# A change to a kernel

A Trainium2 kernel in raw Bass. Each change is traced through the code before it is run; then its result is given, and at the end why.

## The inputs

From the reference program:

~~~python
kernel_name = 'mk_conv_preact_d4_conv_nchw128_r4_c3ca42'
~~~

The reference program's inputs, by name, type and shape:

~~~text
x: float32 [4, 32, 16, 16]
L0_conv_w1: float32 [8, 32]
L0_conv_b1: float32 [8]
L0_conv_bn_gamma: float32 [8]
L0_conv_bn_beta: float32 [8]
L0_conv_bn_mean: float32 [8]
L0_conv_bn_var: float32 [8]
L0_conv_w2: float32 [49, 8]
L0_conv_b2: float32 [49]
L1_conv_conv1_w: float32 [32, 32, 3, 3]
L1_conv_conv1_b: float32 [32]
L1_conv_bn1_g: float32 [32]
L1_conv_bn1_b: float32 [32]
L1_conv_bn1_m: float32 [32]
L1_conv_bn1_v: float32 [32]
L1_conv_off_w: float32 [18, 32, 3, 3]
L1_conv_off_b: float32 [18]
L1_conv_dconv_w: float32 [32, 32, 3, 3]
L1_conv_dconv_b: float32 [32]
L1_conv_bn2_g: float32 [32]
L1_conv_bn2_b: float32 [32]
L1_conv_bn2_m: float32 [32]
L1_conv_bn2_v: float32 [32]
L2_conv_w_d: float32 [5, 32, 32, 1, 9]
L2_conv_w_u: float32 [5, 32, 32, 1, 9]
L2_conv_w_r: float32 [5, 32, 32, 9, 1]
L2_conv_w_l: float32 [5, 32, 32, 9, 1]
L3_conv_gn_weight: float32 [32]
L3_conv_gn_bias: float32 [32]
L3_conv_w1: float32 [64, 32]
L3_conv_b1: float32 [64]
L3_conv_w2: float32 [32, 64]
L3_conv_b2: float32 [32]
~~~

## The kernel

This version passes the check below. Parts that the changes do not touch are left out, as marked.

~~~python
from contextlib import ExitStack
import concourse.bass as bass
from concourse import mybir
F32 = mybir.dt.float32
BF16 = mybir.dt.bfloat16
ALU = mybir.AluOpType
ACT = mybir.ActivationFunctionType
AX = mybir.AxisListType
B, C, H, W = 4, 32, 16, 16
P = B * C
HW = H * W
Q = 32
RANK = 8
K7 = 7
FILTERS = RANK + 1
HALO7 = 8 + K7 - 1
ROWS7 = 11
UNITS7 = 5
HID_BANKS = (1, 2, 0, 1)
TAPS = 9
PAD = H + 2
OFFS = 2 * TAPS * B
NB = 3
STEPS = 20
LANE = 4 * H
DOTS = 4
ROUND = 12582912.0
KNN = 9
LINE = 96
LINES = 3
G = LINES * B
PARTS3 = 3 * KNN * B
SPAN = LINE * LINES
VAR, GAMMA, BIAS, MEAN, BETA = (NB * i for i in range(5))
W1R = 5 * NB
GN_W, GN_B, FFN_B2, FFN_B1, EPS, OFF_B = (W1R + RANK * B + i for i in range(6))
NPAR = OFF_B + OFFS
C_AVG, C_PAIR, C_NORM, C_DOTS = 0, P, 2 * P, 2 * P + B
C_BASE = C_DOTS + DOTS * DOTS * B
C_IOTA = C_BASE + 2 * OFFS
NCST = C_IOTA + 16
CB_EYE, CB_NEG, CB_COUNT, CB_TAP, CB_ONE = 0, LINE, 2 * LINE, 2 * LINE + KNN * B, 2 * LINE + KNN * (B + G)
NCB = CB_ONE + LINE
W_OFF, W_DEF = 0, TAPS * OFFS
NW1 = W_DEF + TAPS * P
WARM = (9, 23, 12, 14, 9, 4)
IMAGE_SHARE = {"vector": (0, 7), "scalar": (7, 11), "gpsimd": (11, 12)}
HAT_GROUPS = ((0, 1), (1, 3), (3, 6), (6, 9))
POOL_UNITS = {(0, 1), (1, 1), (5, 1), (7, 1)}
ABS_AT = (1, 3)
VECTOR_DRAINS = {19, 27, 33, 35}
SPREAD3 = ((3, 0), (7, 8), (4, 2), (5, 4), (6, 6))
DOTS_FIRST = 2
HALVES = (slice(0, P), slice(P, HW))
H_BANKS, Y_BANKS = ((0, 2), (4, 5)), (3, 6)
def pieces(step):
    r = H // 2 ** (5 - step % 5)
    if step // 5 % 2:
        r = (H - r) % H
    return [(r, 0, H - r)] + ([(0, H - r, r)] if r else [])
def updates(steps):
    return sum(len(pieces(n)) for n in range(steps))
def build(nc, x_d, par_d, ident_d, taps_d, wconv_d, wa_d, wb_d, wc_d, cst_d, sel_d, sel0_d, cb_d, out_d):
    with ExitStack() as ctx:
        def sb(name, shape, dt=F32):
            return ctx.enter_context(nc.sbuf_tensor(name, shape, dt))
        def sem(name):
            return ctx.enter_context(nc.semaphore(name))
        def view(ap, *dims):
            return bass.AP(ap.tensor, ap.offset, [list(ap.ap[0])] + [list(d) for d in dims])
        ps = ctx.enter_context(nc.psum_tensor("ps", [P, 8, 512], F32))
# ... lines 72 to 75 left out
        cb = sb("cb", [P, NCB], BF16)
        taps7 = sb("taps7", [P, FILTERS, HALO7, W])
        sel0 = sb("sel0", [3 * Q, RANK * P], BF16)
        zeros = sb("zeros", [P, 512], BF16)
        wa = sb("wa", [P, NW1])
        wconv = sb("wconv", [3 * C, 3 * C])
        wband = sb("wband", [P, STEPS, 12, C])
        wc = sb("wc", [P, 4 * P])
# ... lines 84 to 105 left out
        g1x = sb("g1x", [3 * C, B, PAD * W])
        g1 = sb("g1", [P, HW])
        a1x = sb("a1x", [P, 3, PAD * W])
# ... lines 109 to 121 left out
        avp = sb("avp", [P, PAD, PAD])
        maps = sb("maps", [P, 1 + DOTS, PAD * PAD])
        norms0 = sb("norms0", [B, SPAN + 2 * PAD + 2])
        dots0 = sb("dots0", [DOTS * B, SPAN + 2 * PAD + 2])
        lap = sb("lap", [P, 3, HW])
        df = sb("df", [P, 2, HW])
        mm = sb("mm", [P, 4])
        kn = sb("kn", [P, SPAN], BF16)
        nn = sb("nn", [LINE, KNN, G])
        nc_ = sb("nc_", [LINE, KNN, G])
# ... lines 132 to 140 left out
        wrest = sb("wrest", [LINE, KNN, G])
        wparts = sb("wparts", [LINE, LINES, 3, KNN * B], BF16)
        wrows = sb("wrows", [PARTS3, SPAN], BF16)
        sum3 = sb("sum3", [P, 3, HW])
        gn = sb("gn", [P, 12])
        gnout = sb("gnout", [P, HW])
        enh = sb("enh", [P, HW])
        hff = sb("hff", [P, 2, HW])
        xe = sb("xe", [P, HW])
        y = sb("y", [P, HW])
        x_loaded, par_loaded, ident_loaded = sem("x_loaded"), sem("par_loaded"), sem("ident_loaded")
        taps_loaded, late_taps_loaded, sel0_loaded = sem("taps_loaded"), sem("late_taps_loaded"), sem("sel0_loaded")
        wa_loaded, band_zeroed, band_loaded = sem("wa_loaded"), sem("band_zeroed"), sem("band_loaded")
        cst_loaded, wc_loaded, stored = sem("cst_loaded"), sem("wc_loaded"), sem("stored")
        v_step, a_step, g_step = sem("v_step"), sem("a_step"), sem("g_step")
        bn_std, zeros_ready = sem("bn_std"), sem("zeros_ready")
        bn_ready, borders_zeroed = sem("bn_ready"), sem("borders_zeroed")
        var_ready, std_ready = sem("var_ready"), sem("std_ready")
        g0_ready, g0_turned, g0t_ready = sem("g0_ready"), sem("g0_turned"), sem("g0t_ready")
        f_done, f_ready, fparts_ready = sem("f_done"), sem("f_ready"), sem("fparts_ready")
        hid_done, hid_ready, filt_done = sem("hid_done"), sem("hid_ready"), sem("filt_done")
        prod0_ready, fold0_ready, sum0_ready = sem("prod0_ready"), sem("fold0_ready"), sem("sum0_ready")
        g1_ready, g1_laid = sem("g1_ready"), sem("g1_laid")
        conv_done, a1_ready = sem("conv_done"), sem("a1_ready")
        a1_left, a1_right, off_done = sem("a1_left"), sem("a1_right"), sem("off_done")
        base_ready = sem("base_ready")
        mixed_done, mixed_ready = sem("mixed_done"), sem("mixed_ready")
# ... lines 168 to 173 left out
        y_laid = (sem("pair0_laid"), sem("pair1_laid"))
        z_done, band_doubled = sem("z_done"), sem("band_doubled")
        pair_updated = (sem("pair0_updated"), sem("pair1_updated"))
        t_laid = sem("t_laid")
# ... lines 178 to 193 left out
        def group_of(k):
            return next(c for c, (k0, k1) in enumerate(HAT_GROUPS) if k0 <= k < k1)
        def hat_group(c):
            k0, k1 = HAT_GROUPS[c]
            return view(hats[:, 0, k0, 0, 0:1], (TAPS * 8 * 16, 2), (16, 8 * (k1 - k0)), (1, 16))
        def distances(c):
            k0, k1 = HAT_GROUPS[c]
            return (view(pos[:, 0, 8 * k0:8 * k0 + 1], (OFFS, 2), (1, 8 * (k1 - k0)), (0, 16)),
                    view(cst[:, C_IOTA:C_IOTA + 1], (0, 2), (0, 8 * (k1 - k0)), (1, 16)))
        def flat_group(c):
            k0, k1 = HAT_GROUPS[c]
            return view(hats[:, 0, k0, 0, 0:1], (TAPS * 8 * 16, 2), (1, 128 * (k1 - k0)))
        def inner(padded):
            return padded[:, 1:1 + H, 1:1 + W]
        def rows(flat):
            return flat.rearrange("p (h w) -> p h w", w=W)
        g3v = g3p[:, :].rearrange("p (h w) -> p h w", w=PAD)
        def to_columns(b, j):
            return (view(g2[Q * b:Q * b + Q, j:j + 1], (4, 4), (W, H)),
                    view(yt[Q * j:Q * j + Q, b, 0:1], (H, 4), (1, H)))
        def to_rows(pair, j, i):
            return (view(yt[Q * j:Q * j + Q, 2 * pair, i:i + 1], (LANE, 2), (H, 4), (4, 4)),
                    view(ytb[Q * i:Q * i + Q, 2 * pair, j:j + 1], (LANE, 2), (4, 4), (W, 4)))
        def to_image(b, i):
            return (view(ytb[Q * i:Q * i + Q, b, 0:1], (W, 4), (1, W)),
                    view(t3[Q * b:Q * b + Q, W * i:W * i + 1], (4 * W, 4), (1, W)))
        def to_taps(b, dx):
            frm, to = max(dx - 1, 0), max(1 - dx, 0)
            n = W - abs(dx - 1)
            return (rows(g1[Q * b:Q * b + Q, :])[:, :, frm:frm + n],
                    rows(g1x[C * dx:C * dx + C, b, W:W + HW])[:, :, to:to + n])
        def images(engine):
            share = IMAGE_SHARE[engine]
            return [(n // 3, n % 3) for n in range(*share)]
        def moves(pair, engine):
            share = {"vector": (0, 4), "scalar": (4, 7), "gpsimd": (7, 8)}[engine]
            return [(2 * pair + n // 4, n % 4) for n in range(*share)]
        def turns(pair, engine):
            share = {"vector": (0, 9), "scalar": (9, 14), "gpsimd": (14, 16)}[engine]
            return [(pair, n // 4, n % 4) for n in range(*share)]
        block = ctx.enter_context(nc.Block())
        @block.sync
        def _(sp):
            sp.dma_start(x0[:, :], x_d).then_inc(x_loaded, 16)
            sp.dma_start(par[:, :], par_d).then_inc(par_loaded, 16)
            sp.dma_start(ident[:, :], ident_d).then_inc(ident_loaded, 16)
            sp.dma_start(taps7[:, 0:4, :, :], taps_d[:, 0:4, :, :]).then_inc(taps_loaded, 16)
            sp.dma_start(sel0[:, :], sel0_d).then_inc(sel0_loaded, 16)
            sp.dma_start(taps7[:, 4:FILTERS, :, :], taps_d[:, 4:FILTERS, :, :]).then_inc(late_taps_loaded, 16)
            sp.dma_start(cst[:, :], cst_d).then_inc(cst_loaded, 16)
            sp.dma_start(wconv[:, :], wconv_d).then_inc(wa_loaded, 16)
            sp.dma_start(wa[:, 0:W_DEF], wa_d[:, 0:W_DEF]).then_inc(wa_loaded, 16)
            sp.dma_start(wa[:, W_DEF:NW1], wa_d[:, W_DEF:NW1]).then_inc(wa_loaded, 16)
            sp.wait_ge(band_zeroed, 1)
            for a in range(4):
                sp.dma_start(wband[Q * a:Q * a + Q, :, a:a + TAPS, :], wb_d).then_inc(band_loaded, 16)
            sp.dma_start(wc[:, :], wc_d).then_inc(wc_loaded, 16)
            sp.dma_start(sel[:, :], sel_d).then_inc(wc_loaded, 16)
            sp.dma_start(cb[:, :], cb_d).then_inc(wc_loaded, 16)
            for n, pixels in enumerate(HALVES):
                sp.wait_ge(y_ready, n + 1)
                sp.dma_start(out_d[:, pixels], y[:, pixels]).then_inc(stored, 16)
            sp.wait_ge(stored, 32)
        @block.gpsimd
        def _(g):
            own = [0]
            def step(ins):
                own[0] += 1
                ins.then_inc(g_step, 1)
                g.wait_ge(g_step, own[0])
            for a in range(4):
                part = slice(Q * a, Q * a + Q)
                if a > 0:
                    g.memset(wband[part, :, 0:a, :], 0.0).then_inc(g_step, 1)
                    own[0] += 1
                if a < 3:
                    g.memset(wband[part, :, a + TAPS:12, :], 0.0).then_inc(g_step, 1)
                    own[0] += 1
            g.wait_ge(g_step, own[0])
            g.memset(g1x[:, :, :], 0.0).then_inc(band_zeroed, 1)
            g.memset(a1x[:, :, :], 0.0).then_inc(g_step, 1)
            g.memset(avp[:, :, :], 0.0).then_inc(g_step, 1)
            own[0] += 2
            g.wait_ge(g_step, own[0])
            g.memset(kn[:, :], 1.0).then_inc(g_step, 1)
            g.memset(norms0[:, :], 0.0).then_inc(g_step, 1)
            own[0] += 2
            g.wait_ge(g_step, own[0])
            g.memset(dots0[:, :], 0.0).then_inc(borders_zeroed, 1)
            g.wait_ge(prod0_ready, 1)
            step(g.tensor_tensor(part0[:, 1, :], part0[:, 0, :], prod0[:, 0, 0, :], ALU.add))
            g.wait_ge(prod0_ready, 2)
            step(g.tensor_tensor(part0[:, 2, :], part0[:, 1, :], prod0[:, 1, 0, :], ALU.add))
            step(g.tensor_tensor(part0[:, 3, :], part0[:, 2, :], prod0[:, 1, 1, :], ALU.add))
            g.wait_ge(fold0_ready, 1)
            g.tensor_tensor(part0[:, 5, :], part0[:, 3, :], part0[:, 4, :], ALU.add).then_inc(sum0_ready, 1)
            g.wait_ge(borders_zeroed, 1)
            g.wait_ge(g1_ready, 1)
            for b, dx in images("gpsimd"):
                src, dst = to_taps(b, dx)
                g.tensor_copy(dst, src).then_inc(g1_laid, 1)
            g.wait_ge(g1_laid, 3 * B)
            g.wait_ge(cst_loaded, 16)
            g.wait_ge(par_loaded, 16)
            step(g.tensor_tensor(base[:, :, :], cst[:, C_BASE:C_BASE + 2 * OFFS].rearrange("p (a b) -> p a b", a=2),
                                 view(par[:, OFF_B:OFF_B + 1], (0, 2), (1, OFFS)), ALU.add))
            g.tensor_tensor(base0[:, :, :, :], view(base[:, 0, 0:1], (OFFS, 2), (1, 2 * B), (0, 16)),
                            view(cst[:, C_IOTA:C_IOTA + 1], (0, 2), (0, 2 * B), (1, 16)),
                            ALU.subtract).then_inc(base_ready, 1)
            g.wait_ge(pos_ready, 1)
            def distance(c):
                dist, grid = distances(c)
                g.tensor_tensor(hat_group(c), dist, grid, ALU.subtract).then_inc(dist_ready, 1)
            def multiply(k, half):
                g.wait_ge(hats_ready, group_of(k) + 1)
                if k >= 2:
                    g.wait_ge(turned, 4 * (k - 1))
                g.tensor_tensor(
                    st[:, k % 2, half, :, :].rearrange("p b (y x) -> p b y x", x=W),
                    view(hats[:, half, k, 0, 0:1], (16, B), (1, H), (0, W)),
                    view(hats[:, half, k, B, 0:1], (16, B), (0, H), (1, W)), ALU.mult).then_inc(prod_g, 1)
            distance(1)
            units = sorted(POOL_UNITS)
# ... lines 317 to 326 left out
            for pair in range(2):
                g.wait_ge(pair_updated[pair], updates(STEPS // 2))
                for turn in turns(pair, "gpsimd"):
                    src, dst = to_rows(*turn)
                    g.tensor_copy(dst, src).then_inc(y_laid[pair], 1)
            for pair in range(2):
                g.wait_ge(pair_updated[pair], updates(STEPS))
                for b, i in moves(pair, "gpsimd"):
                    src, dst = to_image(b, i)
                    g.tensor_copy(dst, src).then_inc(t_laid, 1)
            g.wait_ge(g3_ready, 1)
            g.wait_ge(g3p_ready, 3)
            g.tensor_tensor(maps[:, 4, 0:305], g3p[:, 0:305], g3p[:, 19:324], ALU.mult).then_inc(map_g, 1)
            g.wait_ge(av_ready, 1)
            g.tensor_tensor(rows(lap[:, 1, :]), avp[:, 1:1 + H, 0:W], avp[:, 1:1 + H, 2:2 + W],
                            ALU.add).then_inc(lap_ready, 1)
            g.wait_ge(gn_ready, 1)
            g.tensor_scalar(rows(gnout[:, :]), g3v[:, 1:1 + H, 1:1 + W], gn[:, 3:4], par[:, GN_B:GN_B + 1],
                            ALU.mult, ALU.add).then_inc(gnout_ready, 1)
            g.wait_ge(df_ready, 1)
            step(g.tensor_scalar(df[:, 1, :], df[:, 0, :], 7.0, ROUND, ALU.mult, ALU.add))
# ... lines 348 to 355 left out
        def _(a):
            def norm_std(n):
                a.wait_ge(var_ready, n + 1)
                a.activation(std[:, n:n + 1], mv[:, n, 1:2], ACT.Sqrt,
                             bias=par[:, EPS:EPS + 1]).then_inc(std_ready, 1)
            a.wait_ge(zeros_ready, 1)
            a.activation(std[:, 4:5], zeros[:, 0:1], ACT.Sqrt).then_inc(a_step, 1)
            a.wait_ge(par_loaded, 16)
            norm_std(0)
            a.activation(bnstd[:, :], par[:, VAR:VAR + NB], ACT.Sqrt,
                         bias=par[:, EPS:EPS + 1]).then_inc(bn_std, 1)
            a.wait_ge(bn_ready, 1)
            a.wait_ge(f_done, 1)
            a.activation(f0[:, :], ps[0:Q, 0, 0:HW], ACT.Relu, bias=bnshift[0:Q, 0:1],
                         scale=bnscale[0:Q, 0:1]).then_inc(f_ready, 1)
            a.activation(fparts[0:Q, :], ps[0:Q, 0, 0:HW], ACT.Relu, bias=bnshift[0:Q, 0:1],
                         scale=bnscale[0:Q, 0:1]).then_inc(f_ready, 1)
            for i in range(4):
                a.wait_ge(hid_done, i + 1)
                a.activation(hid[:, 2 * i:2 * i + 2, :].rearrange("p r n -> p (r n)"), ps[:, HID_BANKS[i], :],
                             ACT.Copy).then_inc(hid_ready, 1)
            norm_std(1)
            a.wait_ge(borders_zeroed, 1)
            a.wait_ge(g1_ready, 1)
            for b, dx in images("scalar"):
                src, dst = to_taps(b, dx)
                a.activation(dst, src, ACT.Copy).then_inc(g1_laid, 1)
            a.wait_ge(conv_done, 1)
            a.activation(a1x[:, 1, W:W + HW], ps[:, 0, 0:HW], ACT.Relu, bias=bnshift[:, 1:2],
                         scale=bnscale[:, 1:2]).then_inc(a1_ready, 1)
            a.wait_ge(a1_ready, 1)
            a.activation(rows(a1x[:, 2, W:W + HW])[:, :, 0:W - 1], rows(a1x[:, 1, W:W + HW])[:, :, 1:W],
                         ACT.Copy).then_inc(a1_left, 1)
            def mixed_out(n):
                a.wait_ge(mixed_done, n + 1)
                a.activation(mixed[:, n // 3, 384 * (n % 3):384 * (n % 3) + 384], ps[:, 1 + n, 0:384],
                             ACT.Copy).then_inc(mixed_ready, 1)
            def hat(c):
                a.wait_ge(absd_ready, c + 1)
                a.activation(flat_group(c), flat_group(c), ACT.Relu, bias=1.0).then_inc(hats_ready, 1)
            mixed_out(0)
            hat(0)
            mixed_out(1)
            mixed_out(2)
            hat(1)
            for n in range(3, 6):
                mixed_out(n)
            for e in range(4 * TAPS):
                if e == 4:
                    hat(2)
                if e == 12:
                    hat(3)
                if e in VECTOR_DRAINS:
                    continue
                k, kb, pair = e // 4, e // 2 % 2, e % 2
                a.wait_ge(turned, e + 1)
                if k >= 2:
                    a.wait_ge(sampled, 2 * (k - 2) + kb + 1)
                a.activation(s[:, k % 2, kb, 2 * pair:2 * pair + 2, :], ps[:, 1 + e % 6, :],
                             ACT.Copy).then_inc(drained_a, 1)
            a.wait_ge(sampled, 2 * TAPS)
            a.activation(r1[:, :], ps[:, 0, 0:HW], ACT.Relu, bias=bnshift[:, 2:3],
                         scale=bnscale[:, 2:3]).then_inc(r1_ready, 1)
            norm_std(2)
            a.wait_ge(g2_ready, 1)
            for pair in range(2):
                for b, j in moves(pair, "scalar"):
                    src, dst = to_columns(b, j)
                    a.activation(dst, src, ACT.Copy).then_inc(y_laid[pair], 1)
            for pair in range(2):
                a.wait_ge(pair_updated[pair], updates(STEPS // 2))
                for turn in turns(pair, "scalar"):
                    src, dst = to_rows(*turn)
                    a.activation(dst, src, ACT.Copy).then_inc(y_laid[pair], 1)
            for pair in range(2):
                a.wait_ge(pair_updated[pair], updates(STEPS))
                for b, i in moves(pair, "scalar"):
                    src, dst = to_image(b, i)
                    a.activation(dst, src, ACT.Copy).then_inc(t_laid, 1)
            norm_std(3)
            a.wait_ge(g3_ready, 1)
            a.wait_ge(g3p_ready, 3)
            a.activation(maps[:, 0, :], g3p[:, :], ACT.Square).then_inc(sq_ready, 1)
            a.wait_ge(avg_done, 1)
            a.activation(inner(avp), rows(ps[:, 0, 0:HW]), ACT.Copy).then_inc(av_ready, 1)
            a.wait_ge(norms_done, 1)
            a.activation(norms0[:, 0:PAD * PAD], ps[0:B, 7, 0:PAD * PAD], ACT.Copy).then_inc(norms0_ready, 1)
            a.wait_ge(gn_paired, 1)
            a.activation(gn[:, 1:2], ps[:, 5, 0:1], ACT.Sqrt, bias=par[:, EPS:EPS + 1]).then_inc(gn_std, 1)
# ... lines 445 to 458 left out
        def _(v):
            own = [0]
            def step(ins):
                own[0] += 1
                ins.then_inc(v_step, 1)
                v.wait_ge(v_step, own[0])
            def stats(n, image):
                step(v.bn_stats(st6[:, n, :], image))
                v.bn_aggr(mv[:, n, :], st6[:, n, :]).then_inc(var_ready, 1)
            def rstd_of(n):
                v.wait_ge(std_ready, n + 1)
                step(v.reciprocal(rstd[:, n:n + 1], std[:, n:n + 1]))
            def normed(n, out, image, signal):
                v.wait_ge(var_ready, n + 1)
                rstd_of(n)
                v.tensor_scalar(out, image, mv[:, n, 0:1], rstd[:, n:n + 1], ALU.subtract,
                                ALU.mult).then_inc(signal, 1)
            v.memset(zeros[:, :], 0.0).then_inc(zeros_ready, 1)
            v.wait_ge(x_loaded, 16)
            stats(0, x0[:, :])
            normed(0, g0[:, :], x0[:, :], g0_ready)
            v.wait_ge(par_loaded, 16)
            v.wait_ge(bn_std, 1)
            step(v.reciprocal(bnrec[:, :], bnstd[:, :]))
            step(v.tensor_tensor(bnscale[:, :], bnrec[:, :], par[:, GAMMA:GAMMA + NB], ALU.mult))
            step(v.tensor_tensor(bnt[:, :], par[:, BIAS:BIAS + NB], par[:, MEAN:MEAN + NB], ALU.subtract))
            step(v.tensor_tensor(bnrec[:, :], bnt[:, :], bnscale[:, :], ALU.mult))
            v.tensor_tensor(bnshift[:, :], bnrec[:, :], par[:, BETA:BETA + NB], ALU.add).then_inc(bn_ready, 1)
            v.wait_ge(g0_turned, 1)
            v.tensor_copy(g0t[:, :, :], ps[:, 2, 0:2 * P].rearrange("p (a b) -> p a b", a=2)).then_inc(g0t_ready, 1)
            v.wait_ge(f_ready, 2)
# ... lines 490 to 496 left out
            v.wait_ge(hid_ready, 1)
            v.tensor_tensor(prod0[:, 0, 0, :], ps[:, 3, HW:2 * HW], hid[:, 0, :], ALU.mult).then_inc(prod0_ready, 1)
            for i in range(1, UNITS7):
                n = 2 if i < UNITS7 - 1 else 1
                v.wait_ge(filt_done, i + 1)
                v.wait_ge(hid_ready, min(i + 1, 4))
                v.tensor_tensor(prod0[:, i, 0:n, :], ps[:, 3 + i, 0:n * HW].rearrange("p (a b) -> p a b", a=n),
                                hid[:, 2 * i - 1:2 * i - 1 + n, :], ALU.mult).then_inc(prod0_ready, 1)
                if i == 2:
                    v.wait_ge(prod0_ready, 3)
                    v.tensor_tensor(part0[:, 4, :], prod0[:, 2, 0, :], prod0[:, 2, 1, :],
                                    ALU.add).then_inc(fold0_ready, 1)
            v.wait_ge(prod0_ready, UNITS7 - 1)
            step(v.tensor_tensor(part0[:, 6, :], prod0[:, 3, 0, :], prod0[:, 3, 1, :], ALU.add))
            v.wait_ge(prod0_ready, UNITS7)
            step(v.tensor_tensor(part0[:, 7, :], part0[:, 6, :], prod0[:, 4, 0, :], ALU.add))
            v.wait_ge(sum0_ready, 1)
            step(v.tensor_tensor(x1[:, :], part0[:, 7, :], part0[:, 5, :], ALU.add))
            stats(1, x1[:, :])
            v.wait_ge(borders_zeroed, 1)
            normed(1, g1[:, :], x1[:, :], g1_ready)
            v.wait_ge(g1_ready, 1)
            for b, dx in images("vector"):
                src, dst = to_taps(b, dx)
                v.tensor_copy(dst, src).then_inc(g1_laid, 1)
            v.wait_ge(band_loaded, 64)
            for n in range(0, STEPS, 5):
                v.tensor_scalar(wband[:, n:n + 5, :, :], wband[:, n:n + 5, :, :], 2.0, None,
                                ALU.mult).then_inc(band_doubled, 1)
                if n == 0:
                    v.wait_ge(a1_ready, 1)
                    v.tensor_copy(rows(a1x[:, 0, W:W + HW])[:, :, 1:W],
                                  rows(a1x[:, 1, W:W + HW])[:, :, 0:W - 1]).then_inc(a1_right, 1)
            v.wait_ge(off_done, 1)
            v.wait_ge(base_ready, 1)
            v.tensor_tensor(hat_group(0), view(ps[:, 7, 0:1], (OFFS, 2), (1, 2 * B), (0, 16)),
                            base0[:, :, :, :], ALU.add).then_inc(own_dist_ready, 1)
            v.tensor_tensor(pos[:, :, :], ps[:, 7, 0:2 * OFFS].rearrange("p (a b) -> p a b", a=2),
                            base[:, :, :], ALU.add).then_inc(pos_ready, 1)
            def minus_abs(c):
                if c in (0, 2):
                    v.wait_ge(own_dist_ready, c // 2 + 1)
                else:
                    v.wait_ge(dist_ready, c // 2 + 1)
                v.scalar_tensor_tensor(out=flat_group(c), in0=flat_group(c), scalar=-1.0, in1=flat_group(c),
                                       op0=ALU.mult, op1=ALU.min).then_inc(absd_ready, 1)
            def drain(e):
                k, kb, pair = e // 4, e // 2 % 2, e % 2
                v.wait_ge(turned, e + 1)
                if k >= 2:
                    v.wait_ge(sampled, 2 * (k - 2) + kb + 1)
                v.tensor_copy(s[:, k % 2, kb, 2 * pair:2 * pair + 2, :],
                              ps[:, 1 + e % 6, :].rearrange("p (a b) -> p a b", a=2)).then_inc(drained_v, 1)
            minus_abs(0)
            minus_abs(1)
            for k in range(TAPS):
                for half in range(2):
                    if (k, half) in POOL_UNITS:
# ... lines 555 to 558 left out
                    v.tensor_tensor(
                        st[:, k % 2, half, :, :].rearrange("p b (y x) -> p b y x", x=W),
                        view(hats[:, half, k, 0, 0:1], (16, B), (1, H), (0, W)),
                        view(hats[:, half, k, B, 0:1], (16, B), (0, H), (1, W)), ALU.mult).then_inc(prod_v, 1)
                if k == 1:
                    v.wait_ge(pos_ready, 1)
# ... lines 565 to 583 left out
            for n in range(STEPS):
                tens = yt if n < STEPS // 2 else ytb
                for pair in range(2):
# ... lines 587 to 592 left out
                    if n == STEPS // 2 - 1:
                        v.wait_ge(pair_updated[pair], updates(STEPS // 2))
                        for turn in turns(pair, "vector"):
                            src, dst = to_rows(*turn)
                            v.tensor_copy(dst, src).then_inc(y_laid[pair], 1)
                    if n == STEPS - 1:
                        v.wait_ge(pair_updated[pair], updates(STEPS))
                        for b, i in moves(pair, "vector"):
                            src, dst = to_image(b, i)
# ... lines 602 to 614 left out
            for m, off in ((1, 1), (2, PAD - 1), (3, PAD)):
                v.tensor_tensor(maps[:, m, 0:324 - off], g3p[:, 0:324 - off], g3p[:, off:324],
                                ALU.mult).then_inc(map_v, 1)
            v.tensor_scalar(gn[:, 0:1], mv[:, 3, 1:2], rstd[:, 3:4], rstd[:, 3:4], ALU.mult,
                            ALU.mult).then_inc(gn_in, 1)
            v.wait_ge(av_ready, 1)
            step(v.tensor_tensor(rows(lap[:, 0, :]), avp[:, 0:H, 1:1 + W], avp[:, 2:2 + H, 1:1 + W], ALU.add))
# ... lines 622 to 630 left out
            step(v.reciprocal(gn[:, 2:3], gn[:, 1:2]))
            v.tensor_tensor(gn[:, 3:4], gn[:, 2:3], par[:, GN_W:GN_W + 1], ALU.mult).then_inc(gn_ready, 1)
            v.wait_ge(mm_ready, 2)
            v.tensor_scalar(mm[:, 2:3], mm[:, 0:1], mm[:, 1:2], 1e-8, ALU.subtract, ALU.add).then_inc(mm_ready, 1)
            v.wait_ge(nn_ready, 1)
            v.tensor_scalar(nc_[:, :, :], nn[:, :, :], 1e-12, None, ALU.max).then_inc(nc_ready, 1)
            v.wait_ge(mm_ready, 3)
            v.reciprocal(mm[:, 3:4], mm[:, 2:3]).then_inc(mm_ready, 1)
            v.wait_ge(nc_ready, 1)
            v.tensor_tensor(pr[:, :, :], nc_[:, :, :], view(nc_[:, 4, 0:1], (0, KNN), (1, G)),
                            ALU.mult).then_inc(pr_ready, 1)
            v.wait_ge(mm_ready, 4)
            v.tensor_scalar(df[:, 0, :], df[:, 1, :], mm[:, 1:2], mm[:, 3:4], ALU.subtract,
                            ALU.mult).then_inc(df_ready, 1)
            v.wait_ge(pr_ready, 1)
            v.reciprocal(rec[:, :, :], pr[:, :, :]).then_inc(rec_ready, 1)
            v.wait_ge(rec_ready, 1)
            four = "p k (l b) -> p k l b"
            v.tensor_tensor(sim[:, 4, :], ps[0:LINE, 0, 4 * G:5 * G], rec[:, 4, :], ALU.mult).then_inc(sim_ready, 1)
            v.wait_ge(dots_turned, 1)
            v.tensor_tensor(sim[:, 5:9, :].rearrange(four, b=B),
                            view(ps[0:LINE, 2, 192:193], (B, DOTS), (16, LINES), (1, B)),
                            rec[:, 5:9, :].rearrange(four, b=B), ALU.mult).then_inc(sim_ready, 1)
            v.tensor_tensor(sim[:, 0:4, :].rearrange(four, b=B),
                            view(ps[0:LINE, 2, 12:13], (48 - B, DOTS), (16, LINES), (1, B)),
                            rec[:, 0:4, :].rearrange(four, b=B), ALU.mult).then_inc(sim_ready, 1)
            v.wait_ge(sim_ready, 3)
            for o in range(1, KNN):
# ... lines 659 to 667 left out
            every = view(rden[:, 0:1], (0, KNN), (B, LINES), (1, B))
            def part(n):
                return view(wparts[:, 0, n, 0:1], (B, KNN), (PARTS3, LINES), (1, B))
            v.tensor_tensor(wf[:, :, :].rearrange(four, b=B), wts[:, :, :].rearrange(four, b=B), every,
                            ALU.mult).then_inc(v_step, 1)
            own[0] += 1
            step(v.tensor_tensor(part(0), wts[:, :, :].rearrange(four, b=B), every, ALU.mult))
# ... lines 675 to 680 left out
            for n, (bank, k) in enumerate(SPREAD3):
                v.wait_ge(wb_done, n + 1)
                if k == 8:
                    v.tensor_tensor(rows(prod3[:, 8, :]), rows(ps[:, bank, 0:HW]),
                                    view(g3p[:, at[8]:at[8] + 1], (PAD, H), (1, W)), ALU.mult).then_inc(p3_ready, 1)
                else:
                    v.tensor_tensor(prod3[:, k:k + 2, :].rearrange("p k (h w) -> p k h w", w=W),
                                    view(ps[:, bank, 0:1], (HW, 2), (W, H), (1, W)),
                                    view(g3p[:, at[k]:at[k] + 1], (at[k + 1] - at[k], 2), (PAD, H), (1, W)),
                                    ALU.mult).then_inc(p3_ready, 1)
            v.wait_ge(p3_ready, 5)
            step(v.tensor_tensor(sum3[:, 1, :], prod3[:, 6, :], prod3[:, 7, :], ALU.add))
# ... lines 693 to 707 left out
        def _(t):
            def keep_warm(count, bank):
                for _ in range(count):
                    t.matmul(ps[:, bank, :], zeros[:, 0:P], zeros[:, :], start=True, stop=True)
# ... lines 712 to 721 left out
            def filters(i):
                n = 2 if i < UNITS7 - 1 else 1
                out = ps[:, 3 + i, 0:n * HW].rearrange("p (r y x) -> p r y x", r=n, x=W)
                for half in range(2):
                    lo = 3 if half == 0 else 0
                    y0 = 0 if half == 0 else H - ROWS7
                    last = t.matmul(out[:, :, y0:y0 + ROWS7, :], g0t[:, half, :],
                                    taps7[:, 2 * i:2 * i + n, lo:lo + ROWS7, :],
                                    start=(half == 0), stop=(half == 1), skip_group_check=True)
                last.then_inc(filt_done, 1)
            def spread(i):
                if i == 3:
                    t.wait_ge(hid_ready, 1)
                for j in range(2):
                    r = 2 * i + j
                    last = t.matmul(ps[:, HID_BANKS[i], HW * j:HW * j + HW], sel0[:, P * r:P * r + P], fparts[:, :],
                                    start=True, stop=True)
                last.then_inc(hid_done, 1)
# ... lines 740 to 753 left out
            keep_warm(WARM[1], 1)
            t.wait_ge(wa_loaded, 48)
            t.wait_ge(g1_laid, 3 * B)
            for dy in range(3):
# ... lines 758 to 760 left out
            last.then_inc(conv_done, 1)
            t.wait_ge(a1_ready, 1)
            for dx in (1, 0, 2):
                if dx == 0:
                    t.wait_ge(a1_right, 1)
                if dx == 2:
                    t.wait_ge(a1_left, 1)
# ... lines 768 to 777 left out
            def mix(n):
                half, c = n // 3, n % 3
                at = W + P * half
                t.matmul(ps[:, 1 + n, 0:384], a1x[:, 1, at:at + P],
                         wa[:, W_DEF + 384 * c:W_DEF + 384 * c + 384], start=True, stop=True).then_inc(mixed_done, 1)
            for n in range(6):
                mix(n)
            def drained(e):
                v_count = sum(d <= e for d in VECTOR_DRAINS)
                if e in VECTOR_DRAINS:
                    t.wait_ge(drained_v, v_count)
                else:
                    t.wait_ge(drained_a, e + 1 - v_count)
            def products_of(k, half):
                done = [(i, h) for i in range(k + 1) for h in range(2) if (i, h) <= (k, half)]
                pool = sum(u in POOL_UNITS for u in done)
                if (k, half) in POOL_UNITS:
                    t.wait_ge(prod_g, pool)
                else:
                    t.wait_ge(prod_v, len(done) - pool)
            def turn_hats(k, kb, pair, halves):
                e = 4 * k + 2 * kb + pair
                for i in range(2):
                    for half in halves:
                        last = t.transpose(ps[:, 1 + e % 6, HW * i + P * half:HW * i + P * half + P],
                                           st[:, k % 2, half, 2 * pair + i, P * kb:P * kb + P], ident[:, :])
                if 1 in halves:
                    last.then_inc(turned, 1)
            def sample(k):
                for kb in range(2):
                    for pair in range(2):
                        drained(4 * k + 2 * kb + pair)
                    for b in range(B):
                        col = TAPS * C * b + C * k
                        last = t.matmul(ps[Q * b:Q * b + Q, 0, 0:HW], mixed[:, kb, col:col + C],
                                        s[:, k % 2, kb, b, :], start=(k == 0 and kb == 0),
                                        stop=(k == TAPS - 1 and kb == 1))
                    last.then_inc(sampled, 1)
            t.wait_ge(mixed_ready, 4)
            for half in range(2):
                products_of(0, half)
                for kb in range(2):
                    for pair in range(2):
                        turn_hats(0, kb, pair, (half,))
            for k in range(1, TAPS):
                products_of(k, 0)
                products_of(k, 1)
                for kb in range(2):
                    for pair in range(2):
                        e = 4 * k + 2 * kb + pair
                        if e < 6:
                            t.wait_ge(mixed_ready, e + 1)
                        else:
                            drained(e - 6)
                        turn_hats(k, kb, pair, (0, 1))
                sample(k - 1)
            sample(TAPS - 1)
            t.wait_ge(r1_ready, 1)
            keep_warm(WARM[2], 7)
            t.wait_ge(band_doubled, STEPS // 5)
            for n in range(STEPS):
                tens = yt if n < STEPS // 2 else ytb
                for pair in range(2):
                    if n % (STEPS // 2) == 0:
                        t.wait_ge(y_laid[pair], 8 if n == 0 else 8 + 16)
                    else:
                        t.wait_ge(pair_updated[pair], updates(n))
                    for d in (0, -1, 1):
                        frm, to, count = max(d, 0), max(-d, 0), 4 - abs(d)
                        for low in (0, 64):
                            at = 4 * (1 - d) + low // Q
                            last = t.matmul(
                                ps[low:low + 64, pair, 0:2 * LANE].rearrange(
                                    "p (b n) -> p b n", b=2)[:, :, H * to:H * (to + count)],
                                wband[:, n, at:at + 2, :].rearrange("p a c -> p (a c)"),
                                tens[:, 2 * pair:2 * pair + 2, H * frm:H * (frm + count)],
                                start=(d == 0), stop=(d == 1), skip_group_check=True)
# ... lines 855 to 862 left out
            def dots(m):
                t.wait_ge(*((map_v, m + 1) if m < 3 else (map_g, 1)))
                off = (1, PAD - 1, PAD, PAD + 1)[m]
                return t.matmul(ps[0:DOTS * B, 1, 0:324 - off],
                                cst[:, C_DOTS + DOTS * B * m:C_DOTS + DOTS * B * (m + 1)],
                                maps[:, 1 + m, 0:324 - off], start=(m == 0), stop=(m == DOTS - 1),
                                skip_group_check=True)
# ... lines 870 to 940 left out
def kernel(**inputs):
# ... lines 942 to 947 left out
    def per_channel(a):
        return np.tile(a, B)[:, None]
    def per_map(a):
        return np.concatenate([np.repeat(a, B), np.ones(P - RANK * B, f32)])[:, None]
    w1 = np.zeros((B, C, RANK, B), f32)
    for b in range(B):
        w1[b, :, :, b] = f['L0_conv_w1'].T
    off_b = np.repeat(f['L1_conv_off_b'], B)
    par = np.concatenate([
        np.concatenate([per_map(f['L0_conv_' + r]), per_channel(f['L1_conv_' + c1]),
                        per_channel(f['L1_conv_' + c2])], 1)
        for r, c1, c2 in (('bn_var', 'bn1_v', 'bn2_v'), ('bn_gamma', 'bn1_g', 'bn2_g'),
                          ('b1', 'conv1_b', 'dconv_b'), ('bn_mean', 'bn1_m', 'bn2_m'),
                          ('bn_beta', 'bn1_b', 'bn2_b'))
    ] + [w1.reshape(P, RANK * B), per_channel(f['L3_conv_gn_weight']),
         per_channel(f['L3_conv_gn_bias']), per_channel(f['L3_conv_b2']),
         np.tile(f['L3_conv_b1'], 2)[:, None],
         np.full((P, 1), 1e-5, f32), np.tile(off_b, (P, 1))], 1)
    filt = np.concatenate([f['L0_conv_b2'][:, None], f['L0_conv_w2']], 1).reshape(K7, K7, FILTERS)
    taps = np.zeros((8, W, FILTERS, HALO7, W), f32)
    for n in range(8):
        for x in range(W):
            for xo in range(max(0, x - 3), min(W, x + 4)):
                taps[n, x, :, n:n + K7, xo] = filt[::-1, x - xo + 3, :].T
    off = np.zeros((B, C, TAPS, TAPS, 2, B), f32)
    deform = np.zeros((B, C, B, TAPS, C), f32)
    for b in range(B):
        off[b, :, :, :, :, b] = f['L1_conv_off_w'].reshape(TAPS, 2, C, TAPS).transpose(2, 3, 0, 1)
        deform[b, :, b, :, :] = f['L1_conv_dconv_w'].reshape(C, C, TAPS).transpose(1, 2, 0)
    wa = np.concatenate([off.reshape(P, -1), deform.reshape(P, -1)], 1)
    wconv = f['L1_conv_conv1_w'].transpose(3, 1, 2, 0).reshape(3 * C, 3 * C)
    wb = np.concatenate([f['L2_conv_' + n].reshape(5, C, C, TAPS) for n in ('w_d', 'w_u', 'w_r', 'w_l')])
    wb = wb[:, :, :, ::-1].transpose(2, 0, 3, 1)
    wc = np.zeros((P, 4, P), f32)
    for b in range(B):
        i, j = b // 2, b % 2
        wc[C * b:C * b + C, i, 64 * j:64 * j + 64] = f['L3_conv_w1'].T
        wc[64 * j:64 * j + 64, 2 + i, C * b:C * b + C] = f['L3_conv_w2'].T
    part = np.arange(P)
    cst = np.zeros((P, NCST), f32)
    cst[:, C_AVG:C_AVG + P] = (part[:, None] // C == part[None, :] // C) / f32(C)
    cst[:, C_PAIR:C_PAIR + P] = (part[:, None] // 2 == part[None, :] // 2) / f32(2)
    cst[part, C_NORM + part // C] = 1
    for m in range(DOTS):
        cst[part, C_DOTS + DOTS * B * m + B * m + part // C] = 1
    base = np.zeros((P, 2, TAPS, 2, B), f32)
    for half in range(2):
        for k in range(TAPS):
            base[:, half, k, 0, :] = (8 * half + part // W - 1 + k // 3)[:, None]
            base[:, half, k, 1, :] = (part % W - 1 + k % 3)[:, None]
    cst[:, C_BASE:C_BASE + 2 * OFFS] = base.reshape(P, -1)
    cst[:, C_IOTA:C_IOTA + 16] = np.arange(16)
    sel = np.zeros((3, KNN, B, KNN, P), f32)
    for k in range(KNN):
        sel[:, k, part // C, k, part] = 1
    cb = np.zeros((P, NCB), f32)
    cb[:LINE, CB_EYE:CB_EYE + LINE] = np.eye(LINE)
    cb[:LINE, CB_NEG:CB_NEG + LINE] = -np.eye(LINE)
    for b in range(B):
        cb[C * b, CB_COUNT + b:CB_COUNT + KNN * B:B] = -1
    cb[0, CB_TAP:CB_TAP + KNN * G] = np.repeat(np.arange(KNN), G)
    cb[0, CB_ONE:CB_ONE + LINE] = 1
    sel0 = np.zeros((3, RANK * B, RANK, P), f32)
    for r in range(RANK):
        sel0[:, B * r + part // C, r, part] = 1
    arrays = {'x': f['x'].reshape(P, HW), 'par': par, 'ident': np.eye(P, dtype=f32),
              'taps': taps.reshape(P, FILTERS, HALO7, W), 'wconv': wconv, 'wa': wa, 'wb': wb,
              'wc': wc.reshape(P, -1), 'cst': cst}
    arrays = {f'in_{k}': np.ascontiguousarray(v, dtype=f32) for k, v in arrays.items()}
    for k, v in (('sel', sel.reshape(PARTS3, -1)), ('sel0', sel0.reshape(3 * Q, -1)), ('cb', cb)):
        arrays['in_' + k] = v.astype(ml_dtypes.bfloat16)
    nc = bacc.Bacc("TRN2", target_bir_lowering=False, num_devices=1)
    args = [nc.dram_tensor(k, a.shape, F32 if a.dtype == f32 else BF16, kind="ExternalInput").ap()
            for k, a in arrays.items()]
    out = nc.dram_tensor("out", (P, HW), F32, kind="ExternalOutput").ap()
    build(nc, *args, out)
    got = run_bass_kernel_spmd(nc, [arrays], core_ids=[0]).results[0]["out"]
    return got.reshape(B, C, H, W)
~~~

## The check

Each version is built for the chip and then run in the instruction-level simulator with its race detector on. The run must end, and the outputs must be finite and agree with the reference within bounds. A version can fail by a data race, a semaphore race, a deadlock, NaN or inf, wrong values, a read of memory that it has not written, or a refusal by the build. The simulator fills memory that was never written with NaN and refuses most reads of bytes that still belong to an earlier tile. The race detector takes semaphore waits and drains, with what follows from them, as order. Queue order serves between TensorE's matmuls and transposes, except in the row-tile case below; on another engine it does not order a compute instruction's write after an earlier compute instruction's read, whatever the distance. It also counts as data races, when nothing orders them, two engines on one PSUM bank and 32-partition quadrant, reads included; two matmuls from different row tiles of one tiling mode into one bank and quadrant; and two Pool instructions in which different Q7 cores both read or both write the same 16 partitions, the cores being counted from each operand's start partition. A wait on an engine's compute instruction covers its earlier compute instructions. Most reads of SBUF or PSUM bytes last written under another tensor's name are refused, padding included.

## Change 1, to the kernel above

~~~diff
--- before.py
+++ after.py
@@ -49,6 +49,9 @@
 POOL_UNITS = {(0, 1), (1, 1), (5, 1), (7, 1)}
 ABS_AT = (1, 3)
 VECTOR_DRAINS = {19, 27, 33, 35}
+BAND_LOAD = 10
+DOUBLE_AFTER = (21, 25, 29)
+BORDERS = 6
 SPREAD3 = ((3, 0), (7, 8), (4, 2), (5, 4), (6, 6))
 DOTS_FIRST = 2
 HALVES = (slice(0, P), slice(P, HW))
@@ -150,7 +153,7 @@
         y = sb("y", [P, HW])
         x_loaded, par_loaded, ident_loaded = sem("x_loaded"), sem("par_loaded"), sem("ident_loaded")
         taps_loaded, late_taps_loaded, sel0_loaded = sem("taps_loaded"), sem("late_taps_loaded"), sem("sel0_loaded")
-        wa_loaded, band_zeroed, band_loaded = sem("wa_loaded"), sem("band_zeroed"), sem("band_loaded")
+        wa_loaded, band_loaded = sem("wa_loaded"), sem("band_loaded")
         cst_loaded, wc_loaded, stored = sem("cst_loaded"), sem("wc_loaded"), sem("stored")
         v_step, a_step, g_step = sem("v_step"), sem("a_step"), sem("g_step")
         bn_std, zeros_ready = sem("bn_std"), sem("zeros_ready")
@@ -244,9 +247,8 @@
             sp.dma_start(wconv[:, :], wconv_d).then_inc(wa_loaded, 16)
             sp.dma_start(wa[:, 0:W_DEF], wa_d[:, 0:W_DEF]).then_inc(wa_loaded, 16)
             sp.dma_start(wa[:, W_DEF:NW1], wa_d[:, W_DEF:NW1]).then_inc(wa_loaded, 16)
-            sp.wait_ge(band_zeroed, 1)
-            for a in range(4):
-                sp.dma_start(wband[Q * a:Q * a + Q, :, a:a + TAPS, :], wb_d).then_inc(band_loaded, 16)
+            for n in range(0, STEPS, BAND_LOAD):
+                sp.dma_start(wband[:, n:n + BAND_LOAD, :, :], wb_d[:, n:n + BAND_LOAD, :, :]).then_inc(band_loaded, 16)
             sp.dma_start(wc[:, :], wc_d).then_inc(wc_loaded, 16)
             sp.dma_start(sel[:, :], sel_d).then_inc(wc_loaded, 16)
             sp.dma_start(cb[:, :], cb_d).then_inc(wc_loaded, 16)
@@ -261,24 +263,10 @@
                 own[0] += 1
                 ins.then_inc(g_step, 1)
                 g.wait_ge(g_step, own[0])
-            for a in range(4):
-                part = slice(Q * a, Q * a + Q)
-                if a > 0:
-                    g.memset(wband[part, :, 0:a, :], 0.0).then_inc(g_step, 1)
-                    own[0] += 1
-                if a < 3:
-                    g.memset(wband[part, :, a + TAPS:12, :], 0.0).then_inc(g_step, 1)
-                    own[0] += 1
-            g.wait_ge(g_step, own[0])
-            g.memset(g1x[:, :, :], 0.0).then_inc(band_zeroed, 1)
-            g.memset(a1x[:, :, :], 0.0).then_inc(g_step, 1)
-            g.memset(avp[:, :, :], 0.0).then_inc(g_step, 1)
-            own[0] += 2
-            g.wait_ge(g_step, own[0])
-            g.memset(kn[:, :], 1.0).then_inc(g_step, 1)
-            g.memset(norms0[:, :], 0.0).then_inc(g_step, 1)
-            own[0] += 2
-            g.wait_ge(g_step, own[0])
+            g.memset(a1x[:, :, :], 0.0).then_inc(borders_zeroed, 1)
+            g.memset(avp[:, :, :], 0.0).then_inc(borders_zeroed, 1)
+            g.memset(kn[:, :], 1.0).then_inc(borders_zeroed, 1)
+            g.memset(norms0[:, :], 0.0).then_inc(borders_zeroed, 1)
             g.memset(dots0[:, :], 0.0).then_inc(borders_zeroed, 1)
             g.wait_ge(prod0_ready, 1)
             step(g.tensor_tensor(part0[:, 1, :], part0[:, 0, :], prod0[:, 0, 0, :], ALU.add))
@@ -287,7 +275,7 @@
             step(g.tensor_tensor(part0[:, 3, :], part0[:, 2, :], prod0[:, 1, 1, :], ALU.add))
             g.wait_ge(fold0_ready, 1)
             g.tensor_tensor(part0[:, 5, :], part0[:, 3, :], part0[:, 4, :], ALU.add).then_inc(sum0_ready, 1)
-            g.wait_ge(borders_zeroed, 1)
+            g.wait_ge(borders_zeroed, BORDERS)
             g.wait_ge(g1_ready, 1)
             for b, dx in images("gpsimd"):
                 src, dst = to_taps(b, dx)
@@ -375,7 +363,7 @@
                 a.activation(hid[:, 2 * i:2 * i + 2, :].rearrange("p r n -> p (r n)"), ps[:, HID_BANKS[i], :],
                              ACT.Copy).then_inc(hid_ready, 1)
             norm_std(1)
-            a.wait_ge(borders_zeroed, 1)
+            a.wait_ge(borders_zeroed, BORDERS)
             a.wait_ge(g1_ready, 1)
             for b, dx in images("scalar"):
                 src, dst = to_taps(b, dx)
@@ -393,6 +381,9 @@
             def hat(c):
                 a.wait_ge(absd_ready, c + 1)
                 a.activation(flat_group(c), flat_group(c), ACT.Relu, bias=1.0).then_inc(hats_ready, 1)
+            def double_band(n):
+                a.wait_ge(band_loaded, 16 * (n // BAND_LOAD + 1))
+                a.mul(wband[:, n, :, :], wband[:, n, :, :], 2.0).then_inc(band_doubled, 1)
             mixed_out(0)
             hat(0)
             mixed_out(1)
@@ -413,6 +404,8 @@
                     a.wait_ge(sampled, 2 * (k - 2) + kb + 1)
                 a.activation(s[:, k % 2, kb, 2 * pair:2 * pair + 2, :], ps[:, 1 + e % 6, :],
                              ACT.Copy).then_inc(drained_a, 1)
+                if e in DOUBLE_AFTER:
+                    double_band(DOUBLE_AFTER.index(e))
             a.wait_ge(sampled, 2 * TAPS)
             a.activation(r1[:, :], ps[:, 0, 0:HW], ACT.Relu, bias=bnshift[:, 2:3],
                          scale=bnscale[:, 2:3]).then_inc(r1_ready, 1)
@@ -422,6 +415,8 @@
                 for b, j in moves(pair, "scalar"):
                     src, dst = to_columns(b, j)
                     a.activation(dst, src, ACT.Copy).then_inc(y_laid[pair], 1)
+            for n in range(len(DOUBLE_AFTER), STEPS):
+                double_band(n)
             for pair in range(2):
                 a.wait_ge(pair_updated[pair], updates(STEPS // 2))
                 for turn in turns(pair, "scalar"):
@@ -474,6 +469,7 @@
                 v.tensor_scalar(out, image, mv[:, n, 0:1], rstd[:, n:n + 1], ALU.subtract,
                                 ALU.mult).then_inc(signal, 1)
             v.memset(zeros[:, :], 0.0).then_inc(zeros_ready, 1)
+            v.memset(g1x[:, :, :], 0.0).then_inc(borders_zeroed, 1)
             v.wait_ge(x_loaded, 16)
             stats(0, x0[:, :])
             normed(0, g0[:, :], x0[:, :], g0_ready)
@@ -513,20 +509,15 @@
             v.wait_ge(sum0_ready, 1)
             step(v.tensor_tensor(x1[:, :], part0[:, 7, :], part0[:, 5, :], ALU.add))
             stats(1, x1[:, :])
-            v.wait_ge(borders_zeroed, 1)
+            v.wait_ge(borders_zeroed, BORDERS)
             normed(1, g1[:, :], x1[:, :], g1_ready)
             v.wait_ge(g1_ready, 1)
             for b, dx in images("vector"):
                 src, dst = to_taps(b, dx)
                 v.tensor_copy(dst, src).then_inc(g1_laid, 1)
-            v.wait_ge(band_loaded, 64)
-            for n in range(0, STEPS, 5):
-                v.tensor_scalar(wband[:, n:n + 5, :, :], wband[:, n:n + 5, :, :], 2.0, None,
-                                ALU.mult).then_inc(band_doubled, 1)
-                if n == 0:
-                    v.wait_ge(a1_ready, 1)
-                    v.tensor_copy(rows(a1x[:, 0, W:W + HW])[:, :, 1:W],
-                                  rows(a1x[:, 1, W:W + HW])[:, :, 0:W - 1]).then_inc(a1_right, 1)
+            v.wait_ge(a1_ready, 1)
+            v.tensor_copy(rows(a1x[:, 0, W:W + HW])[:, :, 1:W],
+                          rows(a1x[:, 1, W:W + HW])[:, :, 0:W - 1]).then_inc(a1_right, 1)
             v.wait_ge(off_done, 1)
             v.wait_ge(base_ready, 1)
             v.tensor_tensor(hat_group(0), view(ps[:, 7, 0:1], (OFFS, 2), (1, 2 * B), (0, 16)),
@@ -834,9 +825,9 @@
             sample(TAPS - 1)
             t.wait_ge(r1_ready, 1)
             keep_warm(WARM[2], 7)
-            t.wait_ge(band_doubled, STEPS // 5)
             for n in range(STEPS):
                 tens = yt if n < STEPS // 2 else ytb
+                t.wait_ge(band_doubled, n + 1)
                 for pair in range(2):
                     if n % (STEPS // 2) == 0:
                         t.wait_ge(y_laid[pair], 8 if n == 0 else 8 + 16)
@@ -978,6 +969,9 @@
     wconv = f['L1_conv_conv1_w'].transpose(3, 1, 2, 0).reshape(3 * C, 3 * C)
     wb = np.concatenate([f['L2_conv_' + n].reshape(5, C, C, TAPS) for n in ('w_d', 'w_u', 'w_r', 'w_l')])
     wb = wb[:, :, :, ::-1].transpose(2, 0, 3, 1)
+    band = np.zeros((4, C, STEPS, 12, C), f32)
+    for a in range(4):
+        band[a, :, :, a:a + TAPS, :] = wb
     wc = np.zeros((P, 4, P), f32)
     for b in range(B):
         i, j = b // 2, b % 2
@@ -1011,7 +1005,7 @@
     for r in range(RANK):
         sel0[:, B * r + part // C, r, part] = 1
     arrays = {'x': f['x'].reshape(P, HW), 'par': par, 'ident': np.eye(P, dtype=f32),
-              'taps': taps.reshape(P, FILTERS, HALO7, W), 'wconv': wconv, 'wa': wa, 'wb': wb,
+              'taps': taps.reshape(P, FILTERS, HALO7, W), 'wconv': wconv, 'wa': wa, 'wb': band.reshape(P, STEPS, 12, C),
               'wc': wc.reshape(P, -1), 'cst': cst}
     arrays = {f'in_{k}': np.ascontiguousarray(v, dtype=f32) for k, v in arrays.items()}
     for k, v in (('sel', sel.reshape(PARTS3, -1)), ('sel0', sel0.reshape(3 * Q, -1)), ('cb', cb)):
~~~

### Trace

1. The hunks in order.
- Constants BAND_LOAD = 10, DOUBLE_AFTER = (21, 25, 29), BORDERS = 6.
- Semaphore `band_zeroed` removed.
- sync: four quarter loads of `wband` become two, over steps 0-9 and 10-19, both on `band_loaded`.
- gpsimd: the `wband` and `g1x` memsets go. Those of `a1x`, `avp`, `kn`, `norms0` and `dots0` each add 1 to `borders_zeroed`, and the wait becomes 6.
- scalar: wait 6; new `double_band`, called after three drains and then 17 times after the `to_columns` copies.
- vector: memset of `g1x` at the top, wait 6, doubling removed, the a1x right shift kept.
- tensor: one wait on `band_doubled` at 4 becomes `n + 1` per step.
- host: `band` padded to 12 slots, passed as `wb`.

2. Host shapes. `wb` ends as (32, 20, 9, 32). `band[a, :, :, a:a + TAPS, :]` is (32, 20, 9, 32) for a = 0..3, with 3 + 9 = 12 as the upper end. `band.reshape(P, STEPS, 12, C)` is (128, 20, 12, 32), and row 32a + c is quarter a, as the four old loads had it. The zeros that Pool wrote at slots 0:a and a+9:12 come from `np.zeros`. Each new DMA moves 10·12·32·4 = 15360 contiguous bytes per partition on both sides, so nothing of `wband` stays unwritten after both.

3. Removed `band_zeroed`. Its only printed wait was `sp.wait_ge(band_zeroed, 1)`, which goes too. It held the loads behind the Pool memsets of `wband`, and none remain. The loads are the first writers of `wband`.

4. `borders_zeroed`. Increments: Pool gives 5, Vector gives 1, total 6. Can a wait at 6 be met by a subset? No, all six are needed. Pool, ScalarE and VectorE each wait for 6 before touching `g1x`; does anything among the six depend on such a wait? The Vector memset stands before `v.wait_ge(x_loaded, 16)` and the Pool memsets stand first on their queue, so there is no cycle. ScalarE writes `a1x[:, 1, ...]` and later `avp` and `norms0` after its wait. The Vector write to `a1x[:, 0]` follows `v.wait_ge(borders_zeroed, BORDERS)`. TensorE reads `g1x` after `g1_laid` at 12, whose sources all waited for 6.

5. Neighbouring Pool memsets without waits: five different tensors, all from partition 0, so core k writes only its own 16 partitions in each, and no bytes are shared. `own` starts at 0 and `g_step` now has no earlier increment, so the first `step` waits for 1, which agrees. Left-out Pool lines might use `g_step`; the printed ones are consistent.

6. `double_band` calls. e = 21, 25, 29 are outside VECTOR_DRAINS {19, 27, 33, 35}, so the `continue` does not skip them. They call n = 0, 1, 2; the later loop calls n = 3..19, giving 20 increments of `band_doubled`. All come from ScalarE, and its queue is strict FIFO, so TensorE's wait for n + 1 means doublings 0..n have finished. Step n reads `wband[:, n, at:at + 2]` only. The multiply by 2.0 in place over 384 fp32 elements in SBUF is a legal ScalarE operation with one input and one output over the same bytes.

7. Deadlock? TensorE at n = 0 needs `band_doubled` 1 and `y_laid` 8; at n = 3 it needs 4, from ScalarE after its `to_columns` copies, which need only `g2_ready`. Doublings 3..19 wait only on `band_loaded`, and ScalarE reaches `pair_updated` afterwards. Nothing in that chain waits for step 3 of the matmuls. Closed by `for n in range(len(DOUBLE_AFTER), STEPS)` standing before the pair waits.

8. The `band_loaded` waits. Sync issues
`sp.dma_start(wband[:, n:n + BAND_LOAD, :, :], ...).then_inc(band_loaded, 16)` for n = 0 and n = 10, with no wait between. ScalarE runs `a.wait_ge(band_loaded, 16 * (n // BAND_LOAD + 1))`: 16 for n = 0..9, 32 for n = 10..19. Does 16 mean the first load has landed? The two transfers are in flight together, and each adds its 16 in single steps from 16 DMA engines that finish independently. The Trainium skill's page on DMA (why a DMA increments its semaphore by 16) says that with two DMAs in flight on one semaphore, early completions of the second fill the count before the first has landed.

9. Could an earlier event still force the first load complete? ScalarE reaches the first doubling after e = 21, far later in time, and depends on `wa_loaded` at 48 through TensorE. That semaphore belongs to loads issued before the band loads and says nothing of them. No printed instruction before that point waits on `band_loaded` at 32; the Vector wait for 64 was removed. So timing alone separates them. The wait at 16 can be met by for example 10 + 6 increments, while `wband[:, 0]` is still being written in some partitions. The wait at 32 from n = 10 on is a full total and is sound.

10. Comparison with the other loads: `wa_loaded` is waited at 48 of 48, `stored` at 32 of 32, and the two `taps7` loads have separate semaphores. The wait at 16 of 32 is the only printed partial one on DMA increments in flight together. Left-out lines could hold other `wc_loaded` waits, but these do not touch `band_loaded`.

11. The moved Vector copy: `v.wait_ge(a1_ready, 1)` then the read of `a1x[:, 1]`, written by ScalarE under `a1_ready`. It is ordered. Vector's `own` count is unaffected by its removed multiplies.

12. Weighing. Shapes, counts, borders and the tensor waits hold. The fault is `a.wait_ge(band_loaded, 16)` for steps 0-9: increments of either unordered DMA can meet it. The program order is fixed on every schedule, so a detector that looks at who may satisfy a wait should report it whatever the timing. The same gap leaves the multiply unordered with the first load, a data race by consequence, but the ambiguous wait is what is met first. Values would probably be right if it ran, since the loads finish long before. The forecast is a semaphore race on `band_loaded`.

Verdict before the run: it fails with a semaphore race (chance of passing: 12 in 100).

### Result

The version failed with a semaphore race.

~~~text
SemaphoreRace: Activation (I-248) waits for semaphore $107 band_loaded >= 16, which can be met by SP (I-62) (incremented it to 16) and also by SP (I-63) (incremented it to 32): on hardware the wait may pass after either.
~~~

## Trying a fix

Steps 8 and 9 found it: I-248 is a doubling's wait on `band_loaded` >= 16, and I-62 and I-63 are SP's two unordered band loads. Each load needs a count of its own; waiting for 32 throughout would cost steps 0-9 their independence from the second load.

~~~diff
--- before.py
+++ after.py
@@ -154,5 +154,5 @@
         x_loaded, par_loaded, ident_loaded = sem("x_loaded"), sem("par_loaded"), sem("ident_loaded")
         taps_loaded, late_taps_loaded, sel0_loaded = sem("taps_loaded"), sem("late_taps_loaded"), sem("sel0_loaded")
-        wa_loaded, band_loaded = sem("wa_loaded"), sem("band_loaded")
+        wa_loaded, band_loaded = sem("wa_loaded"), (sem("band0_loaded"), sem("band1_loaded"))
         cst_loaded, wc_loaded, stored = sem("cst_loaded"), sem("wc_loaded"), sem("stored")
         v_step, a_step, g_step = sem("v_step"), sem("a_step"), sem("g_step")
@@ -249,5 +249,6 @@
             sp.dma_start(wa[:, W_DEF:NW1], wa_d[:, W_DEF:NW1]).then_inc(wa_loaded, 16)
             for n in range(0, STEPS, BAND_LOAD):
-                sp.dma_start(wband[:, n:n + BAND_LOAD, :, :], wb_d[:, n:n + BAND_LOAD, :, :]).then_inc(band_loaded, 16)
+                sp.dma_start(wband[:, n:n + BAND_LOAD, :, :],
+                             wb_d[:, n:n + BAND_LOAD, :, :]).then_inc(band_loaded[n // BAND_LOAD], 16)
             sp.dma_start(wc[:, :], wc_d).then_inc(wc_loaded, 16)
             sp.dma_start(sel[:, :], sel_d).then_inc(wc_loaded, 16)
@@ -383,5 +384,5 @@
                 a.activation(flat_group(c), flat_group(c), ACT.Relu, bias=1.0).then_inc(hats_ready, 1)
             def double_band(n):
-                a.wait_ge(band_loaded, 16 * (n // BAND_LOAD + 1))
+                a.wait_ge(band_loaded[n // BAND_LOAD], 16)
                 a.mul(wband[:, n, :, :], wband[:, n, :, :], 2.0).then_inc(band_doubled, 1)
             mixed_out(0)
~~~

Each semaphore now receives 16 from one load only, so a wait at 16 is a full total and orders doublings 0-9 after the first load and 10-19 after the second. The semaphore count equals that before change 1, since `band_zeroed` is gone. No wait is added that could close a cycle. The remaining risk is a second fault behind the first, in the unwaited Pool memsets, the moved `g1x` memset or a left-out user of `band_loaded`; the printed lines show none. Chance of passing: 88 in 100.

The patched version passed the check.

The run confirms the cause, and the patch cures the fault in the simulator; it was not run on a chip. Both half loads stay in flight together, each now with a full count to wait for, and nothing of the change is given up. Waiting for 32 on the shared semaphore in `double_band` would also be sound, but it would tie the first ten doublings to the second load.

## Why change 1 failed

The deciding rule is in the message and in the Trainium skill's page on DMA: with two loads in flight on one semaphore, a wait for less than the total of both does not show that a given one has landed. Before the change, `v.wait_ge(band_loaded, 64)` asked for the total of all four loads.

A chip is exposed too: the skill reports stale partitions from this pattern on trn2. Here `a.mul` could double bytes not yet loaded. The doublings come late, so a bad run may be rare (not run).

The trace in hindsight. Steps 8 and 9 decided it. The result settles the question of step 9, whether anything earlier forces the first load complete; the checker found nothing that does.

Step 10 says "The wait at 16 of 32 is the only printed partial one on DMA increments in flight together", and it holds: the other printed DMA waits are 48 of 48, 32 of 32 and single loads at 16. Step 4 is false as worded where it says that VectorE waits for 6 before touching `g1x`: its `v.memset(g1x[:, :, :], 0.0)` stands before any wait and is itself one of the six increments. Only its later copies into `g1x` follow the wait, so the ordering that step 4 concludes still holds.

Step 5 touched left-out Pool lines, and step 10 allowed for left-out `wc_loaded` waits; neither bears on the fault. The data race of step 12 was not reported separately, and the patched version does not have it.

To carry over. When a consumer waits for only some of the DMAs that add to one semaphore, check that the increments of every other DMA on it are ordered after the wait, or after the increments that the wait counts. If neither order holds, the threshold does not identify which DMA has landed. DMAs of one queue that are always waited for together, at their full total, may share a semaphore.
